# A change to a kernel

A Trainium2 kernel in raw Bass. Each change is traced through the code before it is run; then its result is given, and at the end why.

## The inputs

From the reference program:

~~~python
kernel_name = 'mk_early_fusion_d1_tok_img768_r4_5a510f'
~~~

The reference program's inputs, by name, type and shape:

~~~text
x: float32 [32, 3, 96, 96]
txt: float32 [32, 77, 192]
L0_tok_offset_w: float32 [512, 3, 16, 16]
L0_tok_offset_b: float32 [512]
L0_tok_dconv_w: float32 [192, 3, 16, 16]
L0_tok_bn_gamma: float32 [192]
L0_tok_bn_beta: float32 [192]
L0_attn_W_qkv: float32 [192, 576]
L0_attn_b_qkv: float32 [576]
L0_ffn_slots: float32 [64, 192]
L0_ffn_scale: float32 [64]
L0_ffn_fc1_weight: float32 [64, 192, 768]
L0_ffn_fc1_bias: float32 [64, 768]
L0_ffn_fc2_weight: float32 [64, 768, 192]
L0_ffn_fc2_bias: float32 [64, 192]
L0_ffn_norm_weight: float32 [192]
~~~

## The kernel

This version passes the check below. Parts that the changes do not touch are left out, as marked.

~~~python
import numpy as np
import concourse.bass as bass
from concourse import mybir
from contextlib import ExitStack
B, C, IMG, PATCH = 32, 3, 96, 16
D, TXT, SLOTS, FF = 192, 77, 64, 768
PT = 6
HT = PT // 2
TOK = PT * PT + TXT
RAD = 2
WIN = 2 * RAD + 1
QW = HT * PATCH
HALO = QW + 2 * RAD
NPOS = PATCH * QW
KK = PATCH * PATCH
KC = C * KK // 128
TAPS = WIN * WIN
DC = D // 2
NG = B // 2
T2 = 2 * TOK
MS = 4
MG = SLOTS // MS
# ... lines 23 to 29 stand in the diff
    ctx = ExitStack()
    with ctx:
        KEEP, SHARED = 3200, 48896
        arena = ctx.enter_context(nc.sbuf_tensor("arena", [128, KEEP + SHARED], f32))
# ... lines 34 to 36 left out
        def carve(parts, *shape):
            n = int(np.prod(shape))
            at = place["at"]
            place["at"] = at + n
            assert place["at"] <= place["end"], (place, shape)
            v = arena[0:parts, at:at + n]
            names = "abcde"[:len(shape)]
            if len(shape) == 1:
                return v
            return v.rearrange("p (" + " ".join(names) + ") -> p " + " ".join(names),
# ... lines 47 to 54 stand in the diff
        slotv, slotsc = carve(SLOTS, D), carve(SLOTS, 1)
        slot_sq, slot_f = carve(SLOTS, 1), carve(SLOTS, 1)
        slotn = carve(SLOTS, D)
        slotT = carve(DC, 2, SLOTS)
        half_neg = carve(128, 2)
# ... lines 60 to 74 left out
        xc = carve(128, 2, KC, HT, 128)
        woff = carve(128, KC, 2 * KK)
        boff = carve(128, 2 * KK)
        wcv = carve(128, KC, D)
        off = carve(128, 2, 2, HT, KK)
        haty = carve(128, 2, HT, KK)
        hatx = carve(128, WIN, HT, KK)
        hat_t = carve(128, 2, HT, KK)
        prod_v = carve(128, 2, C, HT, KK)
        pool_at = place["at"]
        prod_p = carve(128, 2, C, HT, KK)
        w_p = carve(128, HT, KK)
        gen_more = carve(128, 4, NPOS)
        gen = arena[:, pool_at:pool_at + 11 * NPOS].rearrange("p (a n) -> p a n", n=NPOS)
        outl = carve(128, C, HT, KK)
        corner = carve(128, 12)
        corner_at, corner_idx = carve(128, 12), carve(128, 12)
# ... lines 92 to 97 stand in the diff
        F2R = 2
        f1w = carve(DC + 1, 2, MS, 2, FF)
        f2w = carve(128, F2R, MS, FT, D)
# ... lines 101 to 108 stand in the diff
        tk = carve(TOK, 2, 2, D)
        tkT = carve(DC, 2, 2, T2)
        e1 = carve(SLOTS, 3, 2, TOK)
        e2 = carve(TOK, 2, 2, SLOTS)
# ... lines 113 to 119 left out
        g1T = carve(128, 1, FT, 128)
        y2 = carve(128, 2, D)
        b2 = carve(128, 2, D)
        assert place["at"] <= temps_end
# ... lines 124 to 135 stand in the diff
        y_ps = bank(5)[0:DC, 256:512].rearrange("p (b j s) -> p b j s", b=2, j=2)
        o_ps = bank(6)[0:TOK, 0:2 * D].rearrange("p (b d) -> p b d", d=D)
        l1_ps = bank(0)[0:SLOTS, 0:T2].rearrange("p (b t) -> p b t", t=TOK)
        cT_ps = bank(7)[0:SLOTS, 256:256 + T2].rearrange("p (b t) -> p b t", t=TOK)
        h1_ps = [psum[:, 1024 * q:1024 * q + 1024].rearrange("p (a n) -> p a n", n=512)[:, :, 0:FF // 2] for q in range(2)]
        h1T_ps = psum[:, 2048:2048 + FT * 128]
        y2_ps = bank(6)[:, 0:D]
        fin_ps = [bank(6)[0:TOK, 0:2 * D].rearrange("p (b d) -> p b d", d=D),
# ... lines 144 to 151 stand in the diff
        hats, prod_v_done, prod_p_done = sem("hats"), sem("prod_v_done"), sem("prod_p_done")
        prod_v_used, prod_p_used, outl_used = sem("prod_v_used"), sem("prod_p_used"), sem("outl_used")
        samp_done, conv_done, conv_taken = sem("samp_done"), sem("conv_done"), sem("conv_taken")
        bn_var, bn_rstd, bn_affine, patches = sem("bn_var"), sem("bn_rstd"), sem("bn_affine"), sem("patches")
# ... lines 156 to 164 stand in the diff
        s = {n: sem(n) for n in names.split()}
        fc1_done, gelu_done, h1T_done, h1T_taken, fc2_done, y2_done = (sem(n) for n in ("fc1_done", "gelu_done", "h1T_done", "h1T_taken", "fc2_done", "y2_done"))
        y_moved = [sem("y_moved0"), sem("y_moved1")]
        fin_done, out_done, stored = sem("fin_done"), sem("out_done"), sem("stored")
        def tap_owner(t):
            return "pool" if t % 3 == 2 and t // 3 < POOL_TAPS else "vector"
        OWN = [tap_owner(t) for t in range(TAPS)]
        V_TAPS = OWN.count("vector")
        def nth(t):
            return OWN[:t].count(OWN[t])
        def hat_count(ck, i, j):
            return ck * 2 * WIN + (max(1, j + 2) if i == 0 else WIN + 1 + i)
        def window(ck, i, j):
            return xh[:, :, :, PATCH * ck + i:PATCH * ck + i + PATCH, j:j + PATCH]
        def bcast_c(w):
            return pixels(w.unsqueeze(1).broadcast_to([128, C, HT, KK]))
        def pixels(v):
            return v.rearrange("p c w (r q) -> p c w r q", q=PATCH)
        def steps(g_of_stage):
            last = max(lag for _, lag in g_of_stage)
            for t in range(NG + last):
                for stage, lag in g_of_stage:
                    if 0 <= t - lag < NG:
                        yield stage, t - lag
        block = ctx.enter_context(nc.Block())
# ... lines 190 to 214 stand in the diff
                if q >= 2:
                    sp.wait_ge(fc1_done, q - 1)
                sp.dma_start(f1w[0:DC, q % 2], fc1[MS * q:MS * q + MS].rearrange("s p j f -> p s j f")).then_inc(ld_f1[q % 2], 16)
                sp.dma_start(f1w[DC:DC + 1, q % 2, :, 0, :], fc1_b[MS * q:MS * q + MS].unsqueeze(0)).then_inc(ld_f1[q % 2], 16)
                if q >= F2R:
                    sp.wait_ge(fc2_done, q - F2R + 1)
                sp.dma_start(f2w[:, q % F2R], fc2[MS * q:MS * q + MS].rearrange("s p j d -> p s j d")).then_inc(ld_f2[q % F2R], 16)
# ... lines 222 to 272 stand in the diff
                        pe.wait_ge(conv_taken, 2 * ck + oc)
                    for k in range(KC):
# ... lines 275 to 280 stand in the diff
                last = nc.tensor.transpose(conv_ps[0:DC, SLOTS * j:SLOTS * j + SLOTS], slotn[:, DC * j:DC * j + DC], ident[0:SLOTS, 0:SLOTS])
# ... lines 282 to 292 stand in the diff
                last.then_inc(s["tokT_done"], 1)
            def normed_transpose(g):
                pe.wait_ge(s["xl_done"], g + 1)
                if g >= 1:
                    pe.wait_ge(s["xlT_taken"], g)
                if g >= 5:
                    pe.wait_ge(s["tkT_taken"], g - 4)
                for j in range(2):
                    for b in range(2):
                        last = nc.tensor.transpose(tr_ps[:, j, TOK * b:TOK * b + TOK], xl[:, g % 2, b, DC * j:DC * j + DC], ident[0:TOK, 0:TOK])
                last.then_inc(s["xlT_done"], 1)
# ... lines 304 to 329 stand in the diff
                pe.wait_ge(s["v_taken"], g + 1)
                if g:
                    pe.wait_ge(s["h_done"], g)
                for b in range(2):
                    last = nc.tensor.matmul(o_ps[:, b, :], pt[:, g % 2, b, :], vt[:, g % 3, b, :], start=True, stop=True)
                last.then_inc(s["attn_done"], 1)
            def directions_transpose(g):
# ... lines 337 to 339 left out
                pe.wait_ge(s["xlT_taken"], min(g + 5, NG))
                for j in range(2):
                    for b in range(2):
                        last = nc.tensor.transpose(tr_ps[:, j, TOK * b:TOK * b + TOK], tk[:, g % 2, b, DC * j:DC * j + DC], ident[0:TOK, 0:TOK])
                last.then_inc(s["tkT_done"], 1)
            def logits(g):
# ... lines 346 to 352 stand in the diff
                    for j in range(2):
                        last = nc.tensor.matmul(l2_ps[:, b, :], tkT[:, g % 2, j, TOK * b:TOK * b + TOK], slotT[:, j, :], start=(j == 0), stop=(j == 1))
                last.then_inc(s["logits_done"], 1)
            def weights_transpose(g):
                pe.wait_ge(s["disp_done"], g + 1)
                pe.wait_ge(s["exp2_done"], g + 1)
# ... lines 359 to 365 left out
            def dispatch(g):
                pe.wait_ge(s["dT_taken"], g + 1)
                pe.wait_ge(s["xn_done"], g + 1)
                if g:
                    pe.wait_ge(s["y_taken"], g)
                pe.wait_ge(s["probs_done"], min(g + 6, NG))
                for b in range(2):
# ... lines 373 to 384 stand in the diff
                    pe.wait_ge(gelu_done, q - 1)
                for half in range(2):
                    for j in range(2):
                        rows = DC + 1 - j
# ... lines 389 to 427 left out
        def _(ve):
            n_step = [0]
            def then(ins):
                n_step[0] += 1
                ins.then_inc(v_step, 1)
                ve.wait_ge(v_step, n_step[0])
            def take_offsets(ck, wt):
                n = HT * ck + wt
                ve.wait_ge(off_done, n + 1)
                if ck >= 2 and wt == 0:
                    ve.wait_ge(hats, 2 * WIN * (ck - 1))
                nc.vector.tensor_tensor(off[:, ck % 2, :, wt, :], off_ps.rearrange("p (a q) -> p a q", a=2),
                                        boff.rearrange("p (a q) -> p a q", a=2), ALU.add).then_inc(off_taken, 1)
            def max_offset(ck):
# ... lines 442 to 448 stand in the diff
            ve.wait_ge(ld_x, 16)
            for ck in range(HT):
                for t in range(TAPS):
                    if OWN[t] != "vector":
                        continue
                    i, j = t // WIN, t % WIN
                    n = V_TAPS * ck + nth(t)
# ... lines 456 to 468 stand in the diff
                    ve.wait_ge(conv_taken, 2 * ck + oc + 1)
                    last = nc.vector.bn_stats(bn6[:, oc, ck, :], convs[:, oc, ck, :])
            then(last)
            for oc in range(2):
# ... lines 473 to 477 left out
            nc.vector.tensor_tensor(bn_t, bet, bn_t, ALU.subtract).then_inc(bn_affine, 1)
# ... lines 479 to 485 left out
            def first_stats(g):
                ve.wait_ge(s["h_patches"], g + 1)
                if g == 0:
                    ve.wait_ge(ld_txt, 16)
                if g >= 4:
                    ve.wait_ge(s["xl_done"], g - 3)
                variances(g, mv1[:, g % 4]).then_inc(s["var1_done"], 1)
            def first_norm(g):
                ve.wait_ge(s["rstd1_done"], g + 1)
                if g >= 2:
                    ve.wait_ge(s["xlT_done"], g - 1)
                for b in range(2):
                    last = nc.vector.tensor_scalar(xl[:, g % 2, b, :], h[:, 2 * g + b, :], mv1[:, g % 4, b, 0:1], r1[:, g % 4, b:b + 1], ALU.subtract, ALU.mult)
                last.then_inc(s["xl_done"], 1)
            def values(g):
                ve.wait_ge(s["vproj_done"], g + 1)
                if g >= 3:
                    ve.wait_ge(s["attn_done"], g - 2)
                nc.vector.tensor_tensor(vt[:, g % 3], v_ps, bv.unsqueeze(1).broadcast_to([TOK, 2, D]), ALU.add).then_inc(s["v_taken"], 1)
            def decayed(g):
                ve.wait_ge(s["score_done"], g + 1)
# ... lines 507 to 509 left out
            def residual(g):
                ve.wait_ge(s["attn_done"], g + 1)
                ve.wait_ge(s["xl_done"], g + 1)
# ... lines 513 to 516 left out
            def weighted(g):
# ... lines 518 to 523 left out
            def unit(g):
# ... lines 525 to 531 left out
            def maxima(g):
# ... lines 533 to 536 left out
                if g >= 4:
                    ve.wait_ge(s["exp2_done"], g - 3)
                nc.vector.tensor_reduce(nmax2[:, g % 4, :], l2_ps, AX.X, ALU.max, negate=True).then_inc(s["max_done"], 1)
            def normed_dispatch(g):
# ... lines 541 to 545 left out
            def normed_tokens(g):
                if g >= 2:
                    ve.wait_ge(s["y_done"], g - 1)
# ... lines 549 to 556 stand in the diff
            for q in range(MG):
                ve.wait_ge(h1T_done, q + 1)
                if q:
                    ve.wait_ge(fc2_done, q)
                else:
                    ve.wait_ge(s["y_done"], NG)
# ... lines 563 to 575 left out
        def _(ac):
            n_step = [0]
            def then(ins):
# ... lines 579 to 586 stand in the diff
                n_hat[0] += 1
                t = hat_t[:, n % 2]
                if n >= 2:
                    ac.wait_ge(hats, n - 1)
                then(nc.scalar.activation(t, src, ACT.Abs, bias=-float(center)))
                nc.scalar.activation(dst, t, ACT.Relu, bias=1.0, scale=-1.0).then_inc(hats, 1)
            def last_use(ck, i, j):
                t = WIN * i + j
                v = V_TAPS * ck + OWN[:t + 1].count("vector")
                p = POOL_TAPS * ck + OWN[:t + 1].count("pool")
                if v:
# ... lines 598 to 620 stand in the diff
            ac.wait_ge(slot_td, 1)
            nc.scalar.activation(slotT.rearrange("p j s -> p (j s)"), conv_ps[0:DC, 0:2 * SLOTS], ACT.Copy).then_inc(slot_td2, 1)
            ac.wait_ge(bn_affine, 1)
            for oc in range(2):
                for hot in range(HT):
                    for hop in range(2):
                        src = convs[:, oc, hot, :].rearrange("p (wt hp wp b) -> p hp wt wp b", wt=HT, hp=2, wp=2)[:, hop]
                        dst = patch_tok[:, oc].rearrange("p b (hp ht wp wt) -> p hp ht wt wp b", hp=2, ht=HT, wp=2)[:, hop, hot]
                        last = nc.scalar.activation(dst, src, ACT.Gelu, bias=bn_t[:, oc:oc + 1], scale=bn_s[:, oc:oc + 1])
            last.then_inc(patches, 1)
            def take_patches(g):
                ac.wait_ge(s["tokT_done"], g + 1)
# ... lines 633 to 648 stand in the diff
                    ac.wait_ge(s["f2_done"], g - 3)
                if g >= 2:
                    ac.wait_ge(s["tkT_done"], g - 1)
# ... lines 652 to 654 left out
            def take_directions(g):
                ac.wait_ge(s["tkT_done"], g + 1)
                if g >= 2:
                    ac.wait_ge(s["logits_done"], g - 1)
                nc.scalar.activation(tkT[:, g % 2], tr_ps, ACT.Copy).then_inc(s["tkT_taken"], 1)
            def exps(g):
                ac.wait_ge(s["max_done"], g + 1)
                if g >= 3:
                    ac.wait_ge(s["cT_done"], g - 2)
# ... lines 664 to 666 left out
                if g >= 2:
                    ac.wait_ge(s["cT_done"], g - 1)
                for b in range(2):
                    last = nc.scalar.activation(e2[:, g % 2, b, :], l2_ps[:, b, :], ACT.Exp, bias=nmax2[:, g % 4, b:b + 1], accum_out=sum2[:, 2 * g + b:2 * g + b + 1])
                last.then_inc(s["exp2_done"], 1)
            def take_weights(g):
                ac.wait_ge(s["cT_done"], g + 1)
                if g >= 2:
                    ac.wait_ge(s["y_done"], g - 1)
                for b in range(2):
                    last = nc.scalar.activation(dT[:, g % 2, b, :], dT_ps[:, b, :], ACT.Copy, scale=a2[:, g, b:b + 1])
                last.then_inc(s["dT_taken"], 1)
                nc.scalar.activation(combT[:, 2 * g:2 * g + 2, :], cT_ps, ACT.Copy).then_inc(s["cT_taken"], 1)
# ... lines 680 to 687 stand in the diff
                    if q == 0:
                        ac.wait_ge(s["y_done"], NG)
                    if q < 2:
                        ac.dma_start(b2[:, q % 2, :], fc2_b[q]).then_inc(ld_b2[q % 2], 16)
                    ac.wait_ge(fc1_done, q + 1)
                    if q:
                        ac.wait_ge(h1T_done, q)
                    nc.scalar.activation(g1[:, 0].rearrange("p (a n) -> p a n", a=2), h1_ps[q % 2], ACT.Gelu).then_inc(gelu_done, 1)
                if q:
                    p = q - 1
                    ac.wait_ge(y2_done, p + 1)
                    for i in range(MS):
                        n = MS * p + i
                        ac.dma_start(ybuf[n:n + 1, :, :], y2[32 * i:32 * i + 32, p % 2, :]).then_inc(y_moved[p % 2], 16)
                    if p + 2 < MG:
                        ac.dma_start(b2[:, p % 2, :], fc2_b[p + 2]).then_inc(ld_b2[p % 2], 16)
            for g in range(NG):
                ac.wait_ge(out_done, g + 1)
                o = out[2 * g:2 * g + 2].rearrange("b t d -> t b d")
                ac.dma_start(o[0:TOK - 1], h[0:TOK - 1, 2 * g:2 * g + 2, :]).then_inc(stored, 16)
                ac.dma_start(o[TOK - 1:TOK], h[TOK - 1:TOK, 2 * g:2 * g + 2, :]).then_inc(stored, 16)
            ac.wait_ge(stored, 16 * 2 * NG)
        @block.gpsimd
        def _(gp):
            n_step = [0]
            def then(ins):
                n_step[0] += 1
                ins.then_inc(g_step, 1)
# ... lines 716 to 728 stand in the diff
                count = [0]
                def run(ins):
                    count[0] += 1
                    ins.then_inc(exact_step[ck], 1)
                    gp.wait_ge(exact_step[ck], count[0])
                if pool_made[0]:
                    gp.wait_ge(prod_p_used, pool_made[0])
                gp.dma_start(gen[:, 0:2], grid_in[ck]).then_inc(grid_in_sb[ck], 16)
                gp.wait_ge(grid_in_sb[ck], 16)
# ... lines 738 to 779 left out
                for wt in range(HT):
                    tile_gathered = gathered[HT * ck + wt]
                    with gp.Fori(0, KK) as q:
                        nc.gpsimd.tensor_tensor(corner_at, place_in[:, wt, bass.ds(q, 1)].broadcast_to([128, 12]), corner, ALU.add)
                        gp.drain()
                        nc.gpsimd.tensor_copy(corner_idx.bitcast(i32), corner_at)
                        gp.drain()
                        for n in range(12):
                            gp.indirect_dma_start(corner_val.rearrange("p c k -> p (c k)")[:, n:n + 1], None, x_flat,
                                                  bass.IndirectOffsetOnAxis(ap=corner_idx.bitcast(u32)[:, n:n + 1], axis=0)).then_inc(tile_gathered, 16)
                        gp.wait_ge(tile_gathered, (q + 1) * (16 * 12))
                        nc.gpsimd.tensor_tensor(corner_wv, corner_val, quad[:, :, wt, bass.ds(q, 1)].rearrange("p k o -> p o k").broadcast_to([128, C, 4]), ALU.mult)
                        gp.drain()
                        nc.gpsimd.tensor_tensor(corner_s, corner_wv[:, :, 0:2], corner_wv[:, :, 2:4], ALU.add)
                        gp.drain()
                        nc.gpsimd.tensor_tensor(outl[:, :, wt, bass.ds(q, 1)], corner_s[:, :, 0:1], corner_s[:, :, 1:2], ALU.add)
                        gp.drain()
            pool_made = [0]
            def check_offsets(ck):
                gp.wait_ge(off_maxed, ck + 1)
                if ck:
                    gp.wait_ge(outl_used, ck)
                    then(nc.gpsimd.memset(outl, 0.0))
                then(nc.gpsimd.partition_all_reduce(off_all[:, ck:ck + 1], off_max[:, ck:ck + 1], 128, bass.bass_isa.ReduceOp.max))
                far = gp.value_load(off_all[0:1, ck:ck + 1].bitcast(i32))
                with gp.If(far > int(np.float32(RAD).view(np.int32))):
# ... lines 806 to 811 stand in the diff
                    if OWN[t] != "pool":
                        continue
                    i, j = t // WIN, t % WIN
                    n = POOL_TAPS * ck + nth(t)
                    gp.wait_ge(hats, hat_count(ck, i, j))
                    if n:
                        gp.wait_ge(prod_p_done, n)
                    then(nc.gpsimd.tensor_tensor(w_p, haty[:, (WIN * ck + i) % 2], hatx[:, j], ALU.mult))
                    if n >= 2:
                        gp.wait_ge(prod_p_used, n - 1)
                    nc.gpsimd.tensor_tensor(pixels(prod_p[:, n % 2]), window(ck, i, j), bcast_c(w_p), ALU.mult).then_inc(prod_p_done, 1)
                    pool_made[0] = n + 1
                    if ck + 1 < HT and nth(t) == 6:
                        check_offsets(ck + 1)
# ... lines 826 to 832 stand in the diff
                gp.wait_ge(s["var1_done"], g + 1)
                if g >= 4:
                    gp.wait_ge(s["xl_done"], g - 3)
                then(nc.gpsimd.tensor_scalar(r1[:, g % 4, :], mv1[:, g % 4, :, 1], EPS, None, ALU.add))
                nc.gpsimd.tensor_tensor(r1[:, g % 4, :], r1[:, g % 4, :], half_neg[0:TOK, 0:2], ALU.pow).then_inc(s["rstd1_done"], 1)
            def second_factor(g):
                gp.wait_ge(s["var2_done"], g + 1)
                then(nc.gpsimd.tensor_scalar(a2[:, g, :], mv2[:, g, :, 1], 1.0 + EPS, EPS * EPS, ALU.mult, ALU.add))
                nc.gpsimd.tensor_tensor(a2[:, g, :], a2[:, g, :], half_neg[0:TOK, 0:2], ALU.pow).then_inc(s["a2_done"], 1)
            def unit_factor(g):
                gp.wait_ge(s["ssq_done"], g + 1)
                if g >= 4:
                    gp.wait_ge(s["tok_done"], g - 3)
                gp.wait_ge(s["a2_done"], g + 1)
# ... lines 847 to 850 left out
                nc.gpsimd.tensor_tensor(f2[:, g % 4, :], tmp2[:, g % 4, :], a2[:, g, :], ALU.mult).then_inc(s["f2_done"], 1)
# ... lines 852 to 854 left out
def kernel(x, txt, L0_tok_offset_w, L0_tok_offset_b, L0_tok_dconv_w, L0_tok_bn_gamma, L0_tok_bn_beta, L0_attn_W_qkv,
# ... lines 856 to 867 left out
    w_off = np.asarray(L0_tok_offset_w).reshape(KK, 2, C, halves, 128).transpose(4, 2, 3, 1, 0)
    w_conv = np.asarray(L0_tok_dconv_w).reshape(D, C, halves, 128).transpose(3, 1, 2, 0)
    w_qkv, b_qkv = np.asarray(L0_attn_W_qkv), np.asarray(L0_attn_b_qkv)
    i = np.arange(TOK)
    gap = i[None, :] - i[:, None]
    decay = np.where(gap >= 0, np.float32(ALPHA) ** np.maximum(gap, 0).astype(np.float32), 0) / np.sqrt(np.float32(D))
# ... lines 874 to 876 left out
    wt = np.arange(HT)[None, :, None, None]
    grid = np.zeros((HT, 128, 2, HT, PATCH, PATCH), np.float32)
    for ck in range(HT):
        grid[ck, :, 0] = QW * hop[:, None, None, None] + PATCH * ck + r[None, None, :, None]
        grid[ck, :, 1] = QW * wop[:, None, None, None] + PATCH * wt + r[None, None, None, :]
    corner = (b[:, None, None] * C + np.arange(C)[None, :, None]) * IMG * IMG + np.array([0, 1, IMG, IMG + 1])[None, None, :]
    arrays = {
# ... lines 884 to 886 left out
        "w_off": w_off.reshape(128, KC, 2 * KK),
        "b_off": np.asarray(L0_tok_offset_b).reshape(KK, 2).T.reshape(2 * KK),
        "w_conv": w_conv.reshape(128, KC, D),
# ... lines 890 to 897 stand in the diff
        "fc1": np.asarray(L0_ffn_fc1_weight).reshape(SLOTS, 2, DC, FF).transpose(0, 2, 1, 3),
        "fc1_b": np.asarray(L0_ffn_fc1_bias),
        "fc2": np.asarray(L0_ffn_fc2_weight).reshape(SLOTS, FT, 128, D).transpose(0, 2, 1, 3),
# ... lines 901 to 913 left out
~~~

## The check

Each version is built for the chip and then run in the instruction-level simulator with its race detector on. The run must end, and the outputs must be finite and agree with the reference within bounds. A version can fail by a data race, a semaphore race, a deadlock, NaN or inf, wrong values, a read of memory that it has not written, or a refusal by the build. The simulator fills memory that was never written with NaN and refuses most reads of bytes that still belong to an earlier tile.

## Change 1, to the kernel above

~~~diff
--- before.py
+++ after.py
@@ -23,7 +23,11 @@
 FT = FF // 128
 ALPHA, EPS = 0.99, 1e-5
 POOL_TAPS = 8
-def fusion_program(nc, x_halo, x_cols, x_flat, w_off, b_off, w_conv, bn_g, bn_b, txt, w_qkv, b_qk, b_v,
+OFF_AT = (6, 10, 14)
+TAKE_AT = (9, 13, 18)
+SAMP_HALF = 12
+CONSTS = 8
+def fusion_program(nc, x_halo, x_cols, x_flat, w_off, b_off, w_conv, bn_g, bn_b, txt, wq_t, wk_t, b_q, w_v, b_v,
                    slots, scale, fc1, fc1_b, fc2, fc2_b, norm_w, ident_in, decay_in, grid_in, corner_in, out):
     f32, i32, u32 = mybir.dt.float32, mybir.dt.int32, mybir.dt.uint32
     ALU, ACT, AX = mybir.AluOpType, mybir.ActivationFunctionType, mybir.AxisListType
@@ -47,8 +51,9 @@
                                **{names[i]: shape[i] for i in range(len(shape))})
         ident = carve(128, 128)
         decay = carve(TOK, TOK)
-        wqkv = carve(DC, 2, 3 * D)
-        bqk = carve(DC, 4)
+        wv = carve(DC, 2, D)
+        gram = carve(DC, 2, D + 1)
+        gram0 = carve(DC + 1, 2)
         bv = carve(TOK, D)
         normw = carve(TOK, D)
         gam, bet = carve(DC, 2), carve(DC, 2)
@@ -92,6 +97,10 @@
         corner_val, corner_wv, corner_s = carve(128, C, 4), carve(128, C, 4), carve(128, C, 2)
         samp = carve(128, KC, HT, 128)
         convs = carve(DC, 2, HT, HT * 128)
+        early = samp.rearrange("p k w n -> p (k w n)")[0:DC]
+        wqT = early[:, 0:2 * D].rearrange("p (c n) -> p c n", c=2)
+        wkT = early[:, 2 * D:4 * D + 2].rearrange("p (c n) -> p c n", c=2)
+        bq = early[:, 4 * D + 2:4 * D + 4]
         region(KEEP, KEEP + SHARED)
         h = carve(TOK, B, D)
         patch_tok = carve(DC, 2, B, PT * PT)
@@ -101,8 +110,8 @@
         yT = carve(DC + 1, 2, SLOTS, B)
         temps_at = place["at"]
         xl = carve(TOK, 2, 2, D)
-        xlT = carve(DC, 2, 2, T2)
-        qkT = carve(DC, 2, 4, T2)
+        xlT = carve(DC + 1, 3, 2, T2)
+        uT = carve(DC + 1, 2, 2, T2)
         vt = carve(TOK, 3, 2, D)
         pt = carve(TOK, 2, 2, TOK)
         z = carve(TOK, 3, 2, D)
@@ -124,12 +133,12 @@
         psum = ctx.enter_context(nc.psum_tensor("psum", [128, 8 * 512], f32))
         bank = lambda n: psum[:, 512 * n:512 * n + 512]
         acc = psum[:, 0:KC * HT * 128]
-        w_v = psum[:, 5 * 512:5 * 512 + HT * KK].rearrange("p (w q) -> p w q", q=KK)
+        tap_w = psum[:, 5 * 512:5 * 512 + HT * KK].rearrange("p (w q) -> p w q", q=KK)
         off_ps = conv_ps = bank(7)
-        tok_ps = bank(0)[0:PT * PT, 0:2 * D].rearrange("p (b d) -> p b d", d=D)
+        tok_ps = bank(3)[0:PT * PT, 0:2 * D].rearrange("p (b d) -> p b d", d=D)
         l2_ps = bank(0)[0:TOK, 256:256 + 2 * SLOTS].rearrange("p (b s) -> p b s", s=SLOTS)
         tr_ps = bank(1)[0:DC, 0:2 * T2].rearrange("p (j t) -> p j t", t=T2)
-        qk_ps = [bank(2 + m // 2)[0:DC, (m % 2) * T2:(m % 2 + 1) * T2] for m in range(4)]
+        u_ps = bank(2)[0:DC + 1, 0:2 * T2].rearrange("p (j t) -> p j t", t=T2)
         v_ps = bank(4)[0:TOK, 0:2 * D].rearrange("p (b d) -> p b d", d=D)
         dT_ps = bank(7)[0:TOK, 0:2 * SLOTS].rearrange("p (b s) -> p b s", s=SLOTS)
         s_ps = bank(5)[0:TOK, 0:T2].rearrange("p (b t) -> p b t", t=TOK)
@@ -144,8 +153,8 @@
                   bank(7)[0:TOK, 0:2 * D].rearrange("p (b d) -> p b d", d=D)]
         def sem(name):
             return ctx.enter_context(nc.semaphore(name))
-        ld_x, ld_w, ld_cols, ld_const = sem("ld_x"), sem("ld_w"), [sem("ld_cols0"), sem("ld_cols1")], sem("ld_const")
-        ld_txt = sem("ld_txt")
+        ld_x, ld_woff, ld_w, ld_qk, ld_cols, ld_const = sem("ld_x"), sem("ld_woff"), sem("ld_w"), sem("ld_qk"), [sem("ld_cols0"), sem("ld_cols1")], sem("ld_const")
+        ld_txt, ld_slots = sem("ld_txt"), sem("ld_slots")
         ld_f1, ld_f2 = [sem(f"ld_f1_{i}") for i in range(2)], [sem(f"ld_f2_{i}") for i in range(F2R)]
         ld_b2 = [sem(f"ld_b2_{i}") for i in range(2)]
         off_done, off_taken, off_maxed, off_checked = sem("off_done"), sem("off_taken"), sem("off_maxed"), sem("off_checked")
@@ -156,9 +165,9 @@
         grid_in_sb, exact_step = ([sem(f"{n}_{ck}") for ck in range(HT)] for n in ("grid_in_sb", "exact_step"))
         gathered = [sem(f"gathered_{n}") for n in range(HT * HT)]
         slot_sqd, slot_fd, slot_nd, slot_td, slot_td2 = sem("slot_sqd"), sem("slot_fd"), sem("slot_nd"), sem("slot_td"), sem("slot_td2")
-        consts_made = sem("consts_made")
+        consts_made, gram_done, gram_taken = sem("consts_made"), sem("gram_done"), sem("gram_taken")
         v_step, a_step, g_step = sem("v_step"), sem("a_step"), sem("g_step")
-        names = ("tokT_done h_patches var1_done rstd1_done xl_done xlT_done xlT_taken qk_done qk_taken "
+        names = ("tokT_done h_patches var1_done rstd1_done xl_done xlT_done xlT_taken u_done u_taken "
                  "vproj_done v_taken score_done probs_done attn_done h_done var2_done a2_done z_done ssq_done f2_done "
                  "tok_done tkT_done tkT_taken logits_done max_done exp1_done exp2_done disp_done "
                  "cT_done dT_taken cT_taken xn_done y_done y_taken")
@@ -190,25 +199,22 @@
         @block.sync
         def _(sp):
             sp.dma_start(xc[:, 0], x_cols[0]).then_inc(ld_cols[0], 16)
-            sp.dma_start(woff, w_off).then_inc(ld_w, 16)
+            sp.dma_start(woff, w_off).then_inc(ld_woff, 16)
+            sp.dma_start(wqT, wq_t).then_inc(ld_qk, 16)
+            sp.dma_start(wkT, wk_t).then_inc(ld_qk, 16)
+            sp.dma_start(bq, b_q).then_inc(ld_qk, 16)
             sp.dma_start(boff, b_off.partition_broadcast(128)).then_inc(ld_w, 16)
             sp.dma_start(ident, ident_in).then_inc(ld_w, 16)
             sp.dma_start(xh.rearrange("p c w r q -> p (c w r q)"), x_halo.rearrange("p c w r q -> p (c w r q)")).then_inc(ld_x, 16)
             sp.dma_start(xc[:, 1], x_cols[1]).then_inc(ld_cols[1], 16)
-            sp.dma_start(wcv, w_conv).then_inc(ld_const, 16)
-            sp.dma_start(corner, corner_in).then_inc(ld_const, 16)
-            sp.dma_start(decay, decay_in).then_inc(ld_const, 16)
-            sp.dma_start(wqkv, w_qkv).then_inc(ld_const, 16)
-            sp.dma_start(bqk, b_qk).then_inc(ld_const, 16)
-            sp.dma_start(bv, b_v.partition_broadcast(TOK)).then_inc(ld_const, 16)
-            sp.dma_start(normw, norm_w.partition_broadcast(TOK)).then_inc(ld_const, 16)
-            sp.dma_start(gam, bn_g).then_inc(ld_const, 16)
-            sp.dma_start(bet, bn_b).then_inc(ld_const, 16)
-            sp.dma_start(slotv, slots).then_inc(ld_const, 16)
-            sp.dma_start(slotsc, scale).then_inc(ld_const, 16)
+            for dst, src in ((wcv, w_conv), (decay, decay_in), (wv, w_v), (bv, b_v.partition_broadcast(TOK)),
+                             (normw, norm_w.partition_broadcast(TOK)), (gam, bn_g), (bet, bn_b), (corner, corner_in)):
+                sp.dma_start(dst, src).then_inc(ld_const, 16)
+            sp.dma_start(slotv, slots).then_inc(ld_slots, 16)
+            sp.dma_start(slotsc, scale).then_inc(ld_slots, 16)
             sp.wait_ge(off_done, HT)
             sp.dma_start(xc[:, 0], x_cols[2]).then_inc(ld_cols[0], 16)
-            sp.wait_ge(samp_done, HT)
+            sp.wait_ge(samp_done, 2 * HT)
             sp.dma_start(h[PT * PT:TOK, :, :], txt.rearrange("b t d -> t b d")).then_inc(ld_txt, 16)
             sp.wait_ge(conv_taken, 2 * HT)
             for q in range(MG):
@@ -222,51 +228,30 @@
             sp.wait_ge(stored, 16 * 2 * NG)
         @block.tensor
         def _(pe):
-            def offsets(ck):
+            def offsets(ck, wt):
                 pe.wait_ge(ld_cols[ck % 2], 16 * (ck // 2 + 1))
-                for wt in range(HT):
-                    n = HT * ck + wt
-                    if n:
-                        pe.wait_ge(off_taken, n)
-                    if ck >= 2:
-                        pe.wait_ge(conv_taken, 2 * (ck - 1))
-                    for k in range(KC):
-                        last = nc.tensor.matmul(off_ps, xc[:, ck % 2, k, wt, :], woff[:, k, :], start=(k == 0), stop=(k == KC - 1))
-                    last.then_inc(off_done, 1)
-                    yield
-            def transposed_sum(src, first):
+                n = HT * ck + wt
+                if n:
+                    pe.wait_ge(off_taken, n)
+                if ck >= 2 and wt == 0:
+                    pe.wait_ge(conv_taken, 2 * (ck - 1))
+                for k in range(KC):
+                    last = nc.tensor.matmul(off_ps, xc[:, ck % 2, k, wt, :], woff[:, k, :], start=(k == 0), stop=(k == KC - 1))
+                last.then_inc(off_done, 1)
+            def transposed_sum(src, ck=0, first=False):
                 for n in range(KC * HT):
                     k, wt = n // HT, n % HT
                     c, half = k // 2, k % 2
                     piece = src[:, c, wt, 128 * half:128 * half + 128]
-                    last = nc.tensor.matmul(acc[:, 128 * n:128 * n + 128], piece, ident,
+                    if first and ck and n in (0, SAMP_HALF):
+                        pe.wait_ge(samp_done, 2 * ck - 1 + (n > 0))
+                    last = nc.tensor.matmul(acc[:, 128 * n:128 * n + 128], piece, ident, is_transpose=True,
                                             start=(first and n % 4 == 0), stop=True, skip_group_check=True)
                 return last
-            pe.wait_ge(ld_w, 48)
-            for _ in offsets(0):
-                pass
-            for ck in range(HT):
-                nxt = offsets(ck + 1) if ck + 1 < HT else None
-                if ck:
-                    pe.wait_ge(samp_done, ck)
-                pe.wait_ge(off_checked, ck + 1)
-                transposed_sum(outl, True).then_inc(outl_used, 1)
-                for t in range(TAPS):
-                    if OWN[t] == "vector":
-                        n = V_TAPS * ck + nth(t)
-                        pe.wait_ge(prod_v_done, n + 1)
-                        last = transposed_sum(prod_v[:, n % 2], False)
-                        last.then_inc(prod_v_used, 1)
-                    else:
-                        n = POOL_TAPS * ck + nth(t)
-                        pe.wait_ge(prod_p_done, n + 1)
-                        last = transposed_sum(prod_p[:, n % 2], False)
-                        last.then_inc(prod_p_used, 1)
-                    if nxt is not None and t in (3, 8, 13):
-                        next(nxt)
-                pe.wait_ge(samp_done, ck + 1)
+            def convolve(ck):
                 if ck == 0:
-                    pe.wait_ge(ld_const, 16 * 11)
+                    pe.wait_ge(ld_const, 16 * CONSTS)
+                pe.wait_ge(samp_done, 2 * ck + 2)
                 pe.wait_ge(off_taken, HT * min(ck + 2, HT))
                 for oc in range(2):
                     if 2 * ck + oc:
@@ -275,6 +260,37 @@
                         last = nc.tensor.matmul(conv_ps[0:DC, 0:HT * 128], wcv[:, k, DC * oc:DC * oc + DC],
                                                 samp[:, k].rearrange("p w n -> p (w n)"), start=(k == 0), stop=(k == KC - 1))
                     last.then_inc(conv_done, 1)
+            pe.wait_ge(ld_woff, 16)
+            offsets(0, 0)
+            offsets(0, 1)
+            offsets(0, 2)
+            pe.wait_ge(ld_qk, 48)
+            for i in range(2):
+                for c in range(2):
+                    nc.tensor.matmul(bank(i)[0:DC, 0:D + 1], wqT[:, c, DC * i:DC * i + DC], wkT[:, c, :], start=(c == 0), stop=(c == 1))
+            for j in range(2):
+                for c in range(2):
+                    last = nc.tensor.matmul(bank(2)[0:DC + j, j:j + 1], wkT[:, c, DC * j:DC * j + DC + j], bq[:, c:c + 1], start=(c == 0), stop=(c == 1))
+            last.then_inc(gram_done, 1)
+            pe.wait_ge(gram_taken, 1)
+            pe.wait_ge(ld_w, 32)
+            for ck in range(HT):
+                pe.wait_ge(off_checked, ck + 1)
+                transposed_sum(outl, ck, True).then_inc(outl_used, 1)
+                for t in range(TAPS):
+                    if OWN[t] == "vector":
+                        n = V_TAPS * ck + nth(t)
+                        pe.wait_ge(prod_v_done, n + 1)
+                        transposed_sum(prod_v[:, n % 2]).then_inc(prod_v_used, 1)
+                    else:
+                        n = POOL_TAPS * ck + nth(t)
+                        pe.wait_ge(prod_p_done, n + 1)
+                        transposed_sum(prod_p[:, n % 2]).then_inc(prod_p_used, 1)
+                    if ck and t == 3:
+                        convolve(ck - 1)
+                    if ck + 1 < HT and t in OFF_AT:
+                        offsets(ck + 1, OFF_AT.index(t))
+            convolve(HT - 1)
             pe.wait_ge(slot_nd, 1)
             pe.wait_ge(conv_taken, 2 * HT)
             for j in range(2):
@@ -282,11 +298,10 @@
             last.then_inc(slot_td, 1)
             pe.wait_ge(slot_td2, 1)
             pe.wait_ge(patches, 1)
+            pe.wait_ge(consts_made, 2)
             def back_to_tokens(g):
                 if g:
                     pe.wait_ge(s["h_patches"], g)
-                if g >= 7:
-                    pe.wait_ge(s["exp2_done"], g - 6)
                 for b in range(2):
                     for j in range(2):
                         last = nc.tensor.transpose(tok_ps[:, b, DC * j:DC * j + DC], patch_tok[:, j, 2 * g + b, :], ident[0:DC, 0:DC])
@@ -304,26 +319,26 @@
             def project(g):
                 pe.wait_ge(s["xlT_taken"], g + 1)
                 if g:
-                    pe.wait_ge(s["qk_taken"], g)
-                for m in range(4):
-                    for j in range(2):
-                        last = nc.tensor.matmul(qk_ps[m], wqkv[:, j, DC * m:DC * m + DC], xlT[:, g % 2, j, :], start=(j == 0), stop=(j == 1))
-                last.then_inc(s["qk_done"], 1)
+                    pe.wait_ge(s["u_taken"], g)
+                for j in range(2):
+                    for i in range(2):
+                        last = nc.tensor.matmul(u_ps[0:DC + j, j, :], gram[:, i, DC * j:DC * j + DC + j], xlT[0:DC, g % 3, i, :], start=(i == 0), stop=(i == 1))
+                last.then_inc(s["u_done"], 1)
                 if g:
                     pe.wait_ge(s["v_taken"], g)
                 for b in range(2):
                     for j in range(2):
-                        last = nc.tensor.matmul(v_ps[:, b, :], xlT[:, g % 2, j, TOK * b:TOK * b + TOK], wqkv[:, j, 2 * D:3 * D], start=(j == 0), stop=(j == 1))
+                        last = nc.tensor.matmul(v_ps[:, b, :], xlT[0:DC, g % 3, j, TOK * b:TOK * b + TOK], wv[:, j, :], start=(j == 0), stop=(j == 1))
                 last.then_inc(s["vproj_done"], 1)
             def scores(g):
-                pe.wait_ge(s["qk_taken"], g + 1)
+                pe.wait_ge(s["u_taken"], g + 1)
                 if g:
                     pe.wait_ge(s["probs_done"], g)
                 if g >= 6:
                     pe.wait_ge(s["y_taken"], g - 5)
                 for b in range(2):
                     for j in range(2):
-                        last = nc.tensor.matmul(s_ps[:, b, :], qkT[:, g % 2, 2 + j, TOK * b:TOK * b + TOK], qkT[:, g % 2, j, TOK * b:TOK * b + TOK], start=(j == 0), stop=(j == 1))
+                        last = nc.tensor.matmul(s_ps[:, b, :], xlT[0:DC + j, g % 3, j, TOK * b:TOK * b + TOK], uT[0:DC + j, g % 2, j, TOK * b:TOK * b + TOK], start=(j == 0), stop=(j == 1))
                 last.then_inc(s["score_done"], 1)
             def attend(g):
                 pe.wait_ge(s["probs_done"], g + 1)
@@ -346,7 +361,6 @@
                 pe.wait_ge(s["tkT_taken"], g + 1)
                 if g:
                     pe.wait_ge(s["exp2_done"], g)
-                pe.wait_ge(s["h_patches"], min(g + 7, NG))
                 for j in range(2):
                     nc.tensor.matmul(l1_ps.rearrange("p b t -> p (b t)"), slotT[:, j, :], tkT[:, g % 2, j, :], start=(j == 0), stop=(j == 1))
                 for b in range(2):
@@ -373,12 +387,11 @@
                     for j in range(2):
                         last = nc.tensor.matmul(y_ps[:, b, j, :], xn[:, g % 2, b, DC * j:DC * j + DC], dT[:, g % 2, b, :], start=True, stop=True)
                 last.then_inc(s["y_done"], 1)
-            for stage, g in steps([(dispatch, 9), (weights_transpose, 8), (logits, 7), (directions_transpose, 6), (attend, 4),
-                                   (scores, 3), (project, 2), (normed_transpose, 1), (back_to_tokens, 0)]):
+            for stage, g in steps([(dispatch, 10), (weights_transpose, 9), (logits, 8), (directions_transpose, 7), (attend, 5),
+                                   (scores, 4), (project, 3), (normed_transpose, 2), (back_to_tokens, 0)]):
                 stage(g)
             pe.wait_ge(s["y_taken"], NG)
             pe.wait_ge(s["cT_taken"], NG)
-            pe.wait_ge(consts_made, 2)
             def up(q):
                 pe.wait_ge(ld_f1[q % 2], 32 * (q // 2 + 1))
                 if q >= 2:
@@ -442,7 +455,7 @@
                 ve.wait_ge(off_taken, HT * (ck + 1))
                 nc.vector.tensor_reduce(off_max[:, ck:ck + 1], off[:, ck % 2].rearrange("p a w q -> p (a w q)"), AX.X, ALU.max,
                                         apply_absolute_value=True).then_inc(off_maxed, 1)
-            ve.wait_ge(ld_w, 48)
+            ve.wait_ge(ld_w, 32)
             for wt in range(HT):
                 take_offsets(0, wt)
             max_offset(0)
@@ -456,13 +469,13 @@
                     ve.wait_ge(hats, hat_count(ck, i, j))
                     if n:
                         ve.wait_ge(prod_v_done, n)
-                    then(nc.vector.tensor_tensor(w_v, haty[:, (WIN * ck + i) % 2], hatx[:, j], ALU.mult))
+                    then(nc.vector.tensor_tensor(tap_w, haty[:, (WIN * ck + i) % 2], hatx[:, j], ALU.mult))
                     if n >= 2:
                         ve.wait_ge(prod_v_used, n - 1)
-                    nc.vector.tensor_tensor(pixels(prod_v[:, n % 2]), window(ck, i, j), bcast_c(w_v), ALU.mult).then_inc(prod_v_done, 1)
-                    if ck + 1 < HT and t in (6, 12, 16):
-                        take_offsets(ck + 1, (6, 12, 16).index(t))
-                    if ck + 1 < HT and t == 18:
+                    nc.vector.tensor_tensor(pixels(prod_v[:, n % 2]), window(ck, i, j), bcast_c(tap_w), ALU.mult).then_inc(prod_v_done, 1)
+                    if ck + 1 < HT and t in TAKE_AT:
+                        take_offsets(ck + 1, TAKE_AT.index(t))
+                    if ck + 1 < HT and t == TAKE_AT[-1]:
                         max_offset(ck + 1)
             for ck in range(HT):
                 for oc in range(2):
@@ -549,8 +562,8 @@
                 for b in range(2):
                     last = nc.vector.scalar_tensor_tensor(xn[:, g % 2, b, :], h[:, 2 * g + b, :], mv2[:, g, b, 0:1], normw, ALU.subtract, ALU.mult)
                 last.then_inc(s["xn_done"], 1)
-            for stage, g in steps([(weighted, 5), (unit, 6), (maxima, 7), (normed_tokens, 8), (residual, 4), (decayed, 3),
-                                   (normed_dispatch, 7), (values, 2), (first_norm, 1), (first_stats, 0)]):
+            for stage, g in steps([(weighted, 6), (unit, 7), (first_stats, 1), (maxima, 8), (normed_tokens, 9), (residual, 5), (decayed, 4),
+                                   (values, 3), (first_norm, 1), (normed_dispatch, 8)]):
                 stage(g)
             ve.wait_ge(s["exp2_done"], NG)
             then(nc.vector.reciprocal(rsum2, sum2))
@@ -579,8 +592,6 @@
                 n_step[0] += 1
                 ins.then_inc(a_step, 1)
                 ac.wait_ge(a_step, n_step[0])
-            ac.wait_ge(ld_const, 16 * 11)
-            nc.scalar.activation(slotn, slotv, ACT.Square, accum_out=slot_sq).then_inc(slot_sqd, 1)
             n_hat = [0]
             def hat(dst, src, center):
                 n = n_hat[0]
@@ -598,23 +609,39 @@
                     ac.wait_ge(prod_v_done, v)
                 if p:
                     ac.wait_ge(prod_p_done, p)
+            def hat_row(ck, i):
+                r = WIN * ck + i
+                if r >= 2:
+                    last_use((r - 2) // WIN, (r - 2) % WIN, WIN - 1)
+                hat(haty[:, r % 2], off[:, ck % 2, 0], i - RAD)
+            def first_hats(ck):
+                ac.wait_ge(off_checked, ck + 1)
+                hat_row(ck, 0)
+                for j in range(WIN):
+                    if ck:
+                        last_use(ck - 1, WIN - 1, j)
+                    hat(hatx[:, j], off[:, ck % 2, 1], j - RAD)
+                hat_row(ck, 1)
+            ac.wait_ge(gram_done, 1)
+            for i in range(2):
+                nc.scalar.activation(gram[:, i, :], bank(i)[0:DC, 0:D + 1], ACT.Copy)
+            nc.scalar.activation(gram0[0:DC, 0:1], bank(2)[0:DC, 0:1], ACT.Copy)
+            nc.scalar.activation(gram0[:, 1:2], bank(2)[0:DC + 1, 1:2], ACT.Copy).then_inc(gram_taken, 1)
+            ac.wait_ge(ld_slots, 32)
+            nc.scalar.activation(slotn, slotv, ACT.Square, accum_out=slot_sq).then_inc(slot_sqd, 1)
+            first_hats(0)
             for ck in range(HT):
-                ac.wait_ge(off_checked, ck + 1)
-                for i in range(WIN):
-                    r = WIN * ck + i
-                    if r >= 2:
-                        last_use((r - 2) // WIN, (r - 2) % WIN, WIN - 1)
-                    hat(haty[:, (WIN * ck + i) % 2], off[:, ck % 2, 0], i - RAD)
-                    if i == 0:
-                        for j in range(WIN):
-                            if ck:
-                                last_use(ck - 1, WIN - 1, j)
-                            hat(hatx[:, j], off[:, ck % 2, 1], j - RAD)
+                for i in range(2, WIN):
+                    hat_row(ck, i)
+                if ck + 1 < HT:
+                    first_hats(ck + 1)
                 ac.wait_ge(prod_v_used, V_TAPS * (ck + 1))
                 ac.wait_ge(prod_p_used, POOL_TAPS * (ck + 1))
                 if ck:
                     ac.wait_ge(conv_done, 2 * ck)
-                nc.scalar.activation(samp.rearrange("p k w n -> p (k w n)"), acc, ACT.Copy).then_inc(samp_done, 1)
+                flat_samp = samp.rearrange("p k w n -> p (k w n)")
+                nc.scalar.activation(flat_samp[:, 0:128 * SAMP_HALF], acc[:, 0:128 * SAMP_HALF], ACT.Copy).then_inc(samp_done, 1)
+                nc.scalar.activation(flat_samp[:, 128 * SAMP_HALF:], acc[:, 128 * SAMP_HALF:], ACT.Copy).then_inc(samp_done, 1)
                 for oc in range(2):
                     ac.wait_ge(conv_done, 2 * ck + oc + 1)
                     nc.scalar.activation(convs[:, oc, ck, :], conv_ps[0:DC, 0:HT * 128], ACT.Copy).then_inc(conv_taken, 1)
@@ -633,16 +660,16 @@
                 nc.scalar.activation(h[0:PT * PT, 2 * g:2 * g + 2, :], tok_ps, ACT.Copy).then_inc(s["h_patches"], 1)
             def take_normed(g):
                 ac.wait_ge(s["xlT_done"], g + 1)
-                if g >= 2:
-                    ac.wait_ge(s["vproj_done"], g - 1)
-                nc.scalar.activation(xlT[:, g % 2], tr_ps, ACT.Copy).then_inc(s["xlT_taken"], 1)
-            def take_qk(g):
-                ac.wait_ge(s["qk_done"], g + 1)
+                if g >= 3:
+                    ac.wait_ge(s["score_done"], g - 2)
+                nc.scalar.activation(xlT[0:DC, g % 3], tr_ps, ACT.Copy).then_inc(s["xlT_taken"], 1)
+            def take_queries(g):
+                ac.wait_ge(s["u_done"], g + 1)
                 if g >= 2:
                     ac.wait_ge(s["score_done"], g - 1)
-                for m in range(4):
-                    last = nc.scalar.activation(qkT[:, g % 2, m, :], qk_ps[m], ACT.Identity, bias=bqk[:, m:m + 1])
-                last.then_inc(s["qk_taken"], 1)
+                for j in range(2):
+                    last = nc.scalar.activation(uT[0:DC + j, g % 2, j, :], u_ps[0:DC + j, j, :], ACT.Identity, bias=gram0[0:DC + j, j:j + 1])
+                last.then_inc(s["u_taken"], 1)
             def squares(g):
                 ac.wait_ge(s["z_done"], g + 1)
                 if g >= 4:
@@ -680,8 +707,8 @@
             def take_dispatched(g):
                 ac.wait_ge(s["y_done"], g + 1)
                 nc.scalar.activation(yT[0:DC, :, :, 2 * g:2 * g + 2].rearrange("p j s b -> p b j s"), y_ps, ACT.Copy).then_inc(s["y_taken"], 1)
-            for stage, g in steps([(take_dispatched, 9), (take_weights, 8), (squares, 5), (exps, 7), (take_directions, 6),
-                                   (take_qk, 2), (take_normed, 1), (take_patches, 0)]):
+            for stage, g in steps([(take_dispatched, 10), (take_weights, 9), (take_directions, 7), (squares, 6), (exps, 8),
+                                   (take_queries, 3), (take_normed, 2), (take_patches, 0)]):
                 stage(g)
             for q in range(MG + 1):
                 if q < MG:
@@ -716,13 +743,8 @@
                 gp.wait_ge(g_step, n_step[0])
             nc.gpsimd.memset(half_neg, -0.5)
             nc.gpsimd.memset(outl, 0.0).then_inc(consts_made, 1)
-            gp.wait_ge(ld_const, 16 * 11)
+            gp.wait_ge(ld_const, 16 * CONSTS)
             gp.wait_ge(consts_made, 1)
-            gp.wait_ge(slot_sqd, 1)
-            then(nc.gpsimd.tensor_scalar(slot_f, slot_sq, EPS * EPS, None, ALU.max))
-            then(nc.gpsimd.tensor_tensor(slot_f, slot_f, half_neg[0:SLOTS, 0:1], ALU.pow))
-            then(nc.gpsimd.tensor_tensor(slot_f, slot_f, slotsc, ALU.mult))
-            nc.gpsimd.tensor_tensor(slotn, slotv, slot_f.broadcast_to([SLOTS, D]), ALU.mult).then_inc(slot_nd, 1)
             def gather_outliers(ck):
                 py, px, ry, rx, ti, w0, w1, w2, w3, mask, t = (gen[:, n] for n in range(11))
                 dy, dx = off[:, ck % 2, 0].rearrange("p w q -> p (w q)"), off[:, ck % 2, 1].rearrange("p w q -> p (w q)")
@@ -806,6 +828,11 @@
                     gather_outliers(ck)
                 nc.gpsimd.nop().then_inc(off_checked, 1)
             check_offsets(0)
+            gp.wait_ge(slot_sqd, 1)
+            then(nc.gpsimd.tensor_scalar(slot_f, slot_sq, EPS * EPS, None, ALU.max))
+            then(nc.gpsimd.tensor_tensor(slot_f, slot_f, half_neg[0:SLOTS, 0:1], ALU.pow))
+            then(nc.gpsimd.tensor_tensor(slot_f, slot_f, slotsc, ALU.mult))
+            nc.gpsimd.tensor_tensor(slotn, slotv, slot_f.broadcast_to([SLOTS, D]), ALU.mult).then_inc(slot_nd, 1)
             gp.wait_ge(ld_x, 16)
             for ck in range(HT):
                 for t in range(TAPS):
@@ -826,7 +853,8 @@
             gp.wait_ge(bn_var, 1)
             then(nc.gpsimd.tensor_scalar(bn_r, bn2[:, :, 1], EPS, None, ALU.add))
             nc.gpsimd.tensor_tensor(bn_r, bn_r, half_neg[0:DC, 0:2], ALU.pow).then_inc(bn_rstd, 1)
-            gp.wait_ge(samp_done, HT)
+            gp.wait_ge(samp_done, 2 * HT)
+            nc.gpsimd.memset(xlT[DC:DC + 1, :, 1, :], 1.0)
             nc.gpsimd.memset(yT[DC:DC + 1, 0], 1.0).then_inc(consts_made, 1)
             gp.wait_ge(consts_made, 2)
             def first_rstd(g):
@@ -890,8 +918,10 @@
         "bn_g": np.asarray(L0_tok_bn_gamma).reshape(2, DC).T,
         "bn_b": np.asarray(L0_tok_bn_beta).reshape(2, DC).T,
         "txt": np.asarray(txt),
-        "w_qkv": w_qkv.reshape(2, DC, 3 * D).transpose(1, 0, 2),
-        "b_qk": b_qkv[:2 * D].reshape(4, DC).T,
+        "wq_t": w_qkv[:, 0:D].T.reshape(2, DC, D).transpose(1, 0, 2),
+        "wk_t": np.concatenate([w_qkv[:, D:2 * D].T, b_qkv[D:2 * D, None]], axis=1).reshape(2, DC, D + 1).transpose(1, 0, 2),
+        "b_q": b_qkv[:D].reshape(2, DC).T,
+        "w_v": w_qkv[:, 2 * D:].reshape(2, DC, D).transpose(1, 0, 2),
         "b_v": b_qkv[2 * D:],
         "slots": np.asarray(L0_ffn_slots),
         "scale": np.asarray(L0_ffn_scale).reshape(SLOTS, 1),
~~~

### Trace

1. Hunks in order.
- Constants OFF_AT, TAKE_AT, SAMP_HALF=12 and CONSTS=8 appear, and the signature takes wq_t, wk_t, b_q, w_v.
- wqkv/bqk become wv, gram [96,2,193] and gram0 [97,2].
- wqT, wkT, bq lie inside samp.
- xlT grows to three slots with row 96; qkT becomes uT.
- w_v is renamed tap_w, tok_ps moves to bank 3, and u_ps is bank 2.
- Semaphores ld_woff, ld_qk, ld_slots, gram_done, gram_taken, u_done, u_taken are added.
- PE: offsets is split, transposed_sum uses is_transpose, convolve runs one chunk late, gram matmuls are added, and scores and lags change.
- Vector: take points and lags change.
- Scalar: first_hats comes ahead, and samp is copied in two halves.
- Pool: slot work moves, and xlT's row is set. The host arrays follow.

2. Space. The kept region swaps 1152+4 words for 384+386+2, so it shrinks. xlT plus uT is 1356+904=2260 against 904+1808=2712. early needs 4·192+4=772 of samp's 2304 words. Everything fits.

3. Algebra. wqT[p,c,n] is Wq[n,96c+p]; wkT likewise, with column 192 holding b_k. gram[a,b] is therefore Wq·Wkᵀ, and its last column is Wq·b_k. gram0 holds Wk·b_q for j=0 (96 rows) and j=1 (97 rows, the last being b_k·b_q). u = gramᵀx + gram0. Scores take keys `xlT[0:DC + j, ...]` as lhsT and uT as rhs, so key s lands on partitions as before; row 96 of slot j=1 is 1.0 and adds the query-only term. Values agree with (xWq+b_q)(xWk+b_k).

4. Who writes row 96? `memset(xlT[DC:DC + 1, :, 1, :], 1.0)` carries no increment; the following yT memset does. Both lie on partition 96, one Pool core, which takes its shares in turn. PE waits `consts_made, 2` before the loop. take_normed writes only 0:DC, so all three slots keep the ones.
Does the row hit live bytes? The printed carves put xlT at shared offset 34816. With xh taken as 9360 words, that is prod_p, whose last PE read precedes samp_done 6, awaited by Pool. samp and convs sit far above.

5. Loads. ld_const gets 8 DMAs = 128, matched by 16*CONSTS. ld_w has boff and ident = 32; ld_woff 16; ld_qk 48; ld_slots 32. Pool reads slotv and slotsc after slot_sqd, which Scalar posts after ld_slots 32. gam/bet reach Vector through bn_rstd, behind Pool's ld_const wait.

6. Gram in PSUM: banks 0, 1, 2, one closed group at a time. Scalar copies after gram_done; PE waits gram_taken before clearing bank 0. The samp bytes are overwritten only after Scalar has passed gram_done.

7. Does `is_transpose=True` with start=False still add? The Trainium skill's PSUM page says that transposes of 1- or 2-byte elements never accumulate, while an fp32 transpose sets has_written bits. All operands here are fp32, so the stated exception does not cover them. The operand order is in.T @ identity, as required. Addition by an fp32 transpose is implied, not stated; some doubt stays. Start flags at n=0,4,8,12,16 clear each of the five banks once.

8. Half copies. n<12 is columns 0..1535, banks 0-2. For ck=1, n=0 waits samp_done 1 and n=12 waits 2; for ck=2, 3 and 4. PE never writes a bank Scalar still reads.
convolve(0) waits 2, convolve(1) 4, convolve(2) 6. Scalar's samp write at ck=1 waits conv_done 2 and at ck=2 waits 4, so samp is not overwritten under a matmul.

9. Bank 7 is shared by offsets and convolution. Chunk 0: offsets(1,·) at t=6,10,14, no convolution yet. Chunk 1: convolve(0) at t=3 waits off_taken 6; offsets(2,0) at t=6 waits conv_taken 2. Chunk 2: convolve(1) waits off_taken 9, convolve(2) the same. Taps 9, 13, 18 belong to Vector (remainders 0, 1, 0), so every take is emitted.

10. Could the late convolution deadlock? Scalar at chunk 0 ends with waits for conv_done 1 and 2, both posted by PE in chunk 1 after t=3. Taps 0..3 need at most hats 10+5; first_hats(1) has already given 17. first_hats(1) needs off_checked 2: Vector's maximum at t=18, Pool's check at t=20, both needing only chunk 0 rows already made. It also waits on chunk 0's last products, whose hats rows 2..4 come before. Hat order remains row 0, five columns, row 1, agreeing with hat_count. No cycle.

11. Main loop buffers. take_normed(g) waits score_done g-2, freeing slot g-3; g=3 waits 1. take_queries(g) waits score_done g-1, freeing uT slot g-2. xl: first_norm(g) waits xlT_done g-1. tok_ps is alone in bank 3, so the removed exp2_done and h_patches waits guarded a bank 0 pairing that no longer exists. u_ps is guarded by u_taken and v_ps by v_taken.
tr_ps at step t: directions_transpose(t-7) waits xlT_taken t-2, and normed_transpose(t-2) waits tkT_taken t-6; each covers the last use by the other.
Bank 5: dispatch(t-10) waits probs_done t-4, scores(t-4) waits y_taken t-9. Both cover.

12. Order at a middle step t=10. PE: dispatch 0 needs dT_taken 1 and xn_done 1 from step 9. logits 2 needs exp2_done 2 from step 9. directions 3 needs unit 3, second on Vector. attend 5, scores 6, project 7 need values from step 9. Scalar: directions 3, then squares 4 (z from weighted 4, first on Vector), then exps 2 after maxima 2. Vector: residual 5, decayed 6, values 7 follow PE's order. At t=0 only tokens and patches run; at t=25 only dispatch 15 and take_dispatched 15.

13. Pool's stage list is left out and unchanged. first_stats(g) and first_norm(g) now share a step, with first_rstd between. If Pool placed unit_factor at 5 and second_factor at 4 ahead of first_rstd at 0, Pool's round s needs squares(s-5) and residual(s-4), both emitted at step s+1 before first_norm(s). That closes, but the true lags are unseen.

14. Legality: K=97 and M=97 start at partition 0, the memset starts at 96, and N is at most 512 per bank. The bias gram0[0:97,1:2] is a per-partition pointer.

15. Forecast: no printed line shows a fault. The riskiest new access is PE clearing acc while Scalar copies, closed by `pe.wait_ge(samp_done, 2 * ck - 1 + (n > 0))`. The remaining doubts are fp32 transpose accumulation and Pool's unseen lags.

Verdict before the run: it passes the check (chance of passing: 80 in 100).

### Result

The version passed the check.

## Why change 1 passed

A near version failed with a semaphore race:

~~~text
SemaphoreRace: PE (I-156) waits for semaphore $101 ld_w >= 16, which can be met by SP (I-53) (incremented it to 16) and also by SP (I-58) (incremented it to 48): on hardware the wait may pass after either.
~~~

From that version to this one:

~~~diff
--- before.py
+++ after.py
@@ -154,5 +154,5 @@
         def sem(name):
             return ctx.enter_context(nc.semaphore(name))
-        ld_x, ld_w, ld_qk, ld_cols, ld_const = sem("ld_x"), sem("ld_w"), sem("ld_qk"), [sem("ld_cols0"), sem("ld_cols1")], sem("ld_const")
+        ld_x, ld_woff, ld_w, ld_qk, ld_cols, ld_const = sem("ld_x"), sem("ld_woff"), sem("ld_w"), sem("ld_qk"), [sem("ld_cols0"), sem("ld_cols1")], sem("ld_const")
         ld_txt, ld_slots = sem("ld_txt"), sem("ld_slots")
         ld_f1, ld_f2 = [sem(f"ld_f1_{i}") for i in range(2)], [sem(f"ld_f2_{i}") for i in range(F2R)]
@@ -200,5 +200,5 @@
         def _(sp):
             sp.dma_start(xc[:, 0], x_cols[0]).then_inc(ld_cols[0], 16)
-            sp.dma_start(woff, w_off).then_inc(ld_w, 16)
+            sp.dma_start(woff, w_off).then_inc(ld_woff, 16)
             sp.dma_start(wqT, wq_t).then_inc(ld_qk, 16)
             sp.dma_start(wkT, wk_t).then_inc(ld_qk, 16)
@@ -261,5 +261,5 @@
                                                 samp[:, k].rearrange("p w n -> p (w n)"), start=(k == 0), stop=(k == KC - 1))
                     last.then_inc(conv_done, 1)
-            pe.wait_ge(ld_w, 16)
+            pe.wait_ge(ld_woff, 16)
             offsets(0, 0)
             offsets(0, 1)
@@ -274,5 +274,5 @@
             last.then_inc(gram_done, 1)
             pe.wait_ge(gram_taken, 1)
-            pe.wait_ge(ld_w, 48)
+            pe.wait_ge(ld_w, 32)
             for ck in range(HT):
                 pe.wait_ge(off_checked, ck + 1)
@@ -456,5 +456,5 @@
                 nc.vector.tensor_reduce(off_max[:, ck:ck + 1], off[:, ck % 2].rearrange("p a w q -> p (a w q)"), AX.X, ALU.max,
                                         apply_absolute_value=True).then_inc(off_maxed, 1)
-            ve.wait_ge(ld_w, 48)
+            ve.wait_ge(ld_w, 32)
             for wt in range(HT):
                 take_offsets(0, wt)
~~~

The easiest place to break is the earlier start of the tensor engine. Its first wait is now for the offset weights alone, while later loads are still in flight. In the near version, `woff`, `boff` and `ident` all increment `ld_w`, and the engine waits `pe.wait_ge(ld_w, 16)`. The message says SP (I-53) or SP (I-58) could meet that wait. By the order of the three loads on `ld_w`, the increment to 16 is the `woff` load and the increment to 48 is the `ident` load.

The rule is in the message: a wait must not be satisfiable by an increment that it does not count and that is ordered neither after the wait nor after the increments that it counts. The Trainium skill's DMA page gives the mechanism. DMAs finish independently, and with two in flight on one semaphore, the later one's early engine completions can fill the count. A value of 16 would then not prove that `woff` had landed.

Here `woff` alone increments `ld_woff`, so `pe.wait_ge(ld_woff, 16)` asks for its whole total. `boff` and `ident` give `ld_w` 32, and both `pe.wait_ge(ld_w, 32)` and `ve.wait_ge(ld_w, 32)` ask for all of it. The other grouped constant waits are also full totals: `ld_qk` 48, `ld_slots` 32, `ld_const` 16 * 8 = 128. The kernel before the change had three loads on `ld_w` but waited only for 48. The simulator pass does not settle behaviour on a chip, which was not run.

The trace in hindsight. The forecast was right. Step 5 was decisive: it matched every new load semaphore to its full total. It did not say why `woff` needs its own semaphore, so the near version's fault is closed only by arithmetic. Steps 8 to 12 soundly close the accumulator, bank 7, deadlock and ring risks. Step 13 rested on the left-out Pool stage list, and step 7 left fp32 transpose accumulation open. The pass settles both for the build and simulator only; the chip was not run.

To carry over. When a change lets an engine start after the first of several DMAs that share a semaphore, check that each wait asks for the full total of the increments on that semaphore, save those ordered after the wait or after the increments that it counts, or that the early load has its own.
